# A change to a kernel

A Trainium2 kernel in raw Bass. Each change is traced through the code before it is run; then its result is given, and at the end why.

## The inputs

From the reference program:

~~~python
kernel_name = 'mk_adaln_d1_jaxref_r2_28e614'
~~~

The reference program's inputs, by name, type and shape:

~~~text
L0_attn_u: float32 [4, 1024, 2048]
L0_attn_Lambda_ri: float32 [64, 2]
L0_attn_p_ri: float32 [64, 2]
L0_attn_q_ri: float32 [64, 2]
L0_attn_Vc_ri: float32 [64, 64, 2]
L0_attn_Ct_ri: float32 [1, 64, 2]
L0_attn_Bp: float32 [64, 1]
L0_attn_D: float32 [1]
L0_attn_log_step: float32 [1]
L0_ffn_W: float32 [2048, 2048]
L0_ffn_bias: float32 [2048]
L0_ffn_A: float32 [16, 16, 2048]
L0_ffn_Bf: float32 [16, 2048, 16]
L0_ffn_coeffs: float32 [16]
L0_ffn_scales: float32 [16]
L0_c: float32 [4, 2048]
L0_wmod: float32 [2048, 12288]
~~~

## The kernel

This version passes the check below. Parts that the changes do not touch are left out, as marked.

~~~python
import math
from contextlib import ExitStack
import numpy as np
import concourse.bass as bass
from concourse import mybir
F32 = mybir.dt.float32
F32R = mybir.dt.float32r
ALU = mybir.AluOpType
ACT = mybir.ActivationFunctionType
AX = mybir.AxisListType
P = 128
D = 2048
ROWS = 4096
BATCH = 4
NB = D // P
G = 512
NG = ROWS // G
GPB = NG // BATCH
N_STATE = 64
NMOD = 6
SA, CA, GA, SB, CB, GB, GBIAS = range(NMOD + 1)
# ... lines 22 to 24 left out
ROUND = 1.5 * 2.0 ** 23
CONV_BANKS = 5
BANKS = 8
NE = 16 * 16
ER = NE // P
HALF = D // 2
HB = HALF // P
def semaphores(nc, ctx, names):
    return {n: ctx.enter_context(nc.semaphore(n)) for n in names.split()}
def scalar_of(t, b, c):
# ... lines 35 to 44 stand in the diff
    step((0, 0, 0))
    over_later_groups(eng, step)
def over_later_groups(eng, step):
    with eng.Fori(0, (NG - 2) // 2) as i:
        step((2 * i + 1, 1, i))
        step((2 * i + 2, 0, i + 1))
    step((NG - 1, 1, BATCH - 1))
def following(group):
    g, par, b = group
    if isinstance(g, int):
        return (g + 1, 1 - par, (g + 1) // GPB)
    return (g + 1, 1 - par, b + 1 if par == 1 else b)
def is_first(group):
    return isinstance(group[0], int) and group[0] == 0
def is_last(group):
    return isinstance(group[0], int) and group[0] == NG - 1
# ... lines 61 to 65 left out
SLICES = 4
SLICE = NB // SLICES
# ... lines 68 to 77 left out
KB = 1024
KH = D // 2
def w1_slot(n):
    slot = n % (W1_RING if n < NW1 // 2 else W1_SHORT)
# ... lines 82 to 84 left out
def phase_a(nc, io, keep):
    modT, S_hi, S_lo, ones, epsc = keep["modT"], keep["S_hi"], keep["S_lo"], keep["ones"], keep["eps"]
    with ExitStack() as ctx:
        sb = lambda n, s, d=F32: ctx.enter_context(nc.sbuf_tensor(n, s, d))
        base = nc.sbuf_base
        sb("a_slab", [P, 168 * KB // 4])
        at = lambda n, kib, s, d=F32: nc.alloc_sbuf_tensor_at(n, s, d, offset=base + int(kib * KB))
        X = [at(f"a_x{n}", 32 * n, [P, NB, G]) for n in range(2)]
        H = at("a_h", 64, [P, NB, G])
        h_hi = at("a_h_hi", 96, [P, NB, G], F32R)
        h_lo = at("a_h_lo", 128, [P, NB, G], F32R)
# ... lines 96 to 117 left out
        V = at("k_V", 138.875, [P, 2, 8])
# ... lines 119 to 129 left out
        stat = sb("a_stat", [P, 2, G])
        now = sb("a_now", [P, 2, NB])
# ... lines 132 to 136 left out
        bias = sb("m_bias", [P, NB])
        g1, g2 = (t[:].rearrange("p n b -> p (n b)").rearrange("p (b n) -> p b n", b=BATCH) for t in (ct, ce))
        conv = ctx.enter_context(nc.psum_tensor("a_conv", [P, CONV_BANKS, G], F32))
        mean = ctx.enter_context(nc.psum_tensor("a_mean", [P, G], F32))
        var = ctx.enter_context(nc.psum_tensor("a_var", [P, G], F32))
        mod = ctx.enter_context(nc.psum_tensor("m_mod", [P, SW], F32))
        s = semaphores(nc, ctx, "k_in k_b_ps k_chain k_sq_rdy k_sq2_rdy k_den k_R_rdy "
# ... lines 144 to 152 left out
        x_in = [semaphores(nc, ctx, " ".join(f"a_x_in{n}{c}" for c in range(NC))) for n in range(2)]
        x_in = [list(d.values()) for d in x_in]
        w1_in = list(semaphores(nc, ctx, " ".join(f"m_w1_in{n}" for n in range(W1_RING))).values())
        w2_in = list(semaphores(nc, ctx, " ".join(f"m_w2_in{n}" for n in range(W2_RING))).values())
        block = ctx.enter_context(nc.Block())
# ... lines 158 to 160 left out
        def _(sp):
            def load(group, c):
                g, par, _ = group
                sp.dma_start(X[par][:, c * CB4:(c + 1) * CB4, :],
                             of_group(io["x"], g, c * CB4, CB4)).then_inc(x_in[par][c], 16)
            def store(group, c):
                g, par, _ = group
                sp.wait_ge(s["a_x2_rdy"], NB * g + (c + 1) * CB4)
                sp.dma_start(of_group(io["x2"], g, c * CB4, CB4),
                             X[par][:, c * CB4:(c + 1) * CB4, :]).then_inc(s["a_x2_out"], 16)
            def store_stat(g):
                sp.wait_ge(s["a_stat_rdy"], g + 1)
                sp.dma_start(of_group(io["stat"], g, 0, 2), stat[:]).then_inc(s["a_stat_out"], 16)
            def tiles1(r):
                for k in range(NB):
                    n = NB * r + k
                    slot, _ = w1_slot(n)
                    if n >= W1_RING:
                        sp.wait_ge(s["m_w_used"], max(o for o in range(n) if w1_slot(o)[0] == slot) + 1)
                    for m in range(3):
                        sp.dma_start(w1[slot][m][:], io["wmod1"][m, r, k]).then_inc(w1_in[slot], 16)
            def tiles2(g, ks):
                for k in ks:
                    sp.wait_ge(s["m_w_used"], NW1 + NB * (g - 1) + max(k + 1 - W2_RING, 0))
# ... lines 185 to 187 left out
            def step(group):
                g = group[0]
                tiles = not is_last(group)
                if tiles:
                    tiles2(g, range(0, 4))
                store(group, 0)
                for c in range(NC):
                    if tiles:
                        tiles2(g, [4 + c])
                    if not is_last(group):
                        if c == 0:
                            sp.wait_ge(s["a_x2_out"], 16 * NC * g + 16)
                            sp.wait_ge(s["a_sum2"], (NB - 1) * (g - 1) + NB - 1)
                        sp.wait_ge(s["a_dev2"], NP2 * (g - 1) + 2 * (c + 1))
                        load(following(group), c)
                store(group, 1)
                store_stat(g - 1)
                if tiles:
                    tiles2(g, range(8, 13))
                store(group, 2)
                if tiles:
                    tiles2(g, range(13, NB))
                store(group, 3)
            first = (0, 0, 0)
            for dst, src in ((ct[:], io["cT"]), (ident[:], io["ident"]), (bias[:], io["biasT"]),
                             (ones[:], io["ones"]), (epsc[:], io["eps"])):
                sp.dma_start(dst, src).then_inc(s["m_in"], 16)
# ... lines 215 to 232 left out
        def _(pe):
            mm = nc.tensor.matmul
# ... lines 235 to 238 left out
            def cauchy_sums():
                pe.wait_ge(s["k_R_rdy"], 1)
                for h in range(2):
                    part = slice(64 * h, 64 * h + 64)
                    for j in range(NB):
                        out = conv[part, 4, 8 + 8 * j:16 + 8 * j]
                        mm(out, kt[4][part, j:KH:NB], V[part, 0, :], start=True, stop=False)
                        last = mm(out, kt[5][part, j:KH:NB], V[part, 1, :], start=False, stop=True)
# ... lines 247 to 256 left out
            def flip_strip():
                pe.wait_ge(s["k_strip_in"], 16)
                for n in range(4):
                    last = mm(conv[:, n, :], flip[:], strip[:, n * G:(n + 1) * G], start=True, stop=True)
                last.then_inc(s["k_strip_ps"], 1)
            def tile1(r, k):
# ... lines 263 to 265 left out
                slot, fills = w1_slot(n)
                pe.wait_ge(w1_in[slot], 48 * fills)
                for m in range(3):
                    last = mm(mod[32 * m:32 * m + BATCH, :], sl[:, k, :], w1[slot][m][:],
# ... lines 270 to 316 left out
            def step(group):
                g = group[0]
                for u, (j, a) in enumerate(UNITS):
                    if u == AT_MEAN2:
                        mean2(g - 1)
                    if u == AT_VAR2:
                        var2(g - 1)
                    if not is_last(group):
                        if u in AT_TILE:
                            tile2(g, AT_TILE.index(u))
                        if u == AT_MEAN1:
                            mean1(g + 1)
                        if u == AT_VAR1:
                            var1(g + 1)
                        if u == AT_TURN:
                            turn(SLICES + g, TURNS)
                    unit(g, j, a)
# ... lines 334 to 376 left out
        def _(dve):
# ... lines 378 to 472 left out
            def collect(rounds, used, n, cols):
                dve.wait_ge(s["m_w_used"], used)
                for m in range(n):
                    last = v.tensor_copy(rows[32 * m:32 * m + BATCH, 0:cols], mod[32 * m:32 * m + BATCH, 0:cols])
                last.then_inc(s["m_rows_rdy"], 1)
            def gate(dst, n):
                a, b = g1[:, :, 0:n], g2[:, :, 0:n]
                mlink = lambda ins: link(ins, "m_chain")
                v.tensor_scalar(a, dst, 0.0, 2.0, ALU.is_ge, mul)
                mlink(v.tensor_scalar(b, dst, -1.0, None, mul))
                v.tensor_scalar(a, a, -1.0, None, add)
                mlink(v.tensor_tensor(b, b, dst, ALU.max))
                mlink(v.tensor_scalar(b, b, 0.25, None, ALU.max))
                mlink(v.tensor_tensor(dst, a, b, mul))
            def slice_scalars(r):
                dve.wait_ge(s["m_turned"], r + 1)
                src = mod[:].rearrange("p (n q c) -> p n q c", n=SLICE, q=4)
                for m in range(3):
                    c0 = m * NB + r * SLICE
                    last = v.tensor_copy(modT[:, :, c0:c0 + SLICE], src[:, :, m, 0:BATCH].rearrange("p n b -> p b n"))
                last.then_inc(s["m_spread"], 1)
                dve.wait_ge(s["m_spread"], r + 1)
                comp = lambda m: modT[:, :, m * NB + r * SLICE:m * NB + (r + 1) * SLICE]
                v.tensor_scalar(comp(CA), comp(CA), 1.0, None, add).then_inc(s["m_slice_rdy"], 1)
                gate(comp(GA), SLICE)
            def sixth_scalars(group):
# ... lines 499 to 502 left out
                for n in range(TURNS):
                    dst = modT[:, :, bass.DynSlice((3 + i) * NB + (0 if par == 1 else NB // 2) + n, 4, TURNS)]
                    last = v.tensor_scalar(dst, src[:, n, :, 0:BATCH].rearrange("p q b -> p b q"), 1.0, None, mul)
                last.then_inc(s["m_spread"], 1)
            def finish_scalars():
                dve.wait_ge(s["m_spread"], SLICES + 6)
                comp = lambda m: modT[:, :, m * NB:(m + 1) * NB]
# ... lines 510 to 516 left out
            def epilogue(group, *js):
                g, par, b = group
                for j in js:
                    dve.wait_ge(s["a_conv_rdy"], NB * g + j + 1)
                    x = X[par][:, j, :]
                    v.scalar_tensor_tensor(x, conv[:, j % CONV_BANKS, :], scalar_of(modT, b, GA * NB + j), x,
                                           mul, add).then_inc(s["a_x2_rdy"], 1)
            def add_squares(g, n, rdy, chain):
                dve.wait_ge(rdy, NP2 * g + n + 1)
                t = sq[:, n % 2]
                if n == 0:
                    v.tensor_tensor(sqa[:], t[:, 0, :], t[:, 1, :], add).then_inc(chain, 1)
                    return
                base = (NB - 1) * g + 2 * n - 1
                dve.wait_ge(chain, base)
                v.tensor_tensor(sqa[:], sqa[:], t[:, 0, :], add).then_inc(chain, 1)
                dve.wait_ge(chain, base + 1)
                v.tensor_tensor(sqa[:], sqa[:], t[:, 1, :], add).then_inc(chain, 1)
            def variance2(group, ns):
                g, par, _ = group
# ... lines 537 to 549 left out
            def variance1(group, ns):
                g, par, _ = group
# ... lines 552 to 561 left out
            def finish2(g):
# ... lines 563 to 566 left out
                v.reciprocal(stat[:, 1, :], sqa[:]).then_inc(s["a_stat_rdy"], 1)
# ... lines 568 to 575 left out
            def step(group):
# ... lines 577 to 579 left out
                last = is_last(group)
# ... lines 581 to 621 left out
            first = (0, 0, 0)
# ... lines 623 to 650 left out
        def _(pool):
            v = nc.gpsimd
            def sum1(group, loads):
                g, par, _ = group
                if not is_first(group):
                    pool.wait_ge(s["a_mean1"], g)
                for n in range(1, NB):
                    if n == 1 or n % CB4 == 0:
                        pool.wait_ge(x_in[par][n // CB4], 16 * loads)
                    if n == 1:
                        v.tensor_tensor(acc1[:], X[par][:, 0, :], X[par][:, 1, :], ALU.add).then_inc(s["a_sum1"], 1)
                    else:
                        pool.wait_ge(s["a_sum1"], (NB - 1) * g + n - 1)
                        v.tensor_tensor(acc1[:], acc1[:], X[par][:, n, :], ALU.add).then_inc(s["a_sum1"], 1)
            def sum2(group, *js):
                g, par, _ = group
                for j in js:
                    pool.wait_ge(s["a_x2_rdy"], NB * g + j + 1)
                    if j == 0:
                        continue
                    if j == 1:
                        if not is_first(group):
                            pool.wait_ge(s["a_mean2"], g)
                        v.tensor_tensor(acc2[:], X[par][:, 0, :], X[par][:, 1, :], ALU.add).then_inc(s["a_sum2"], 1)
                    else:
                        pool.wait_ge(s["a_sum2"], (NB - 1) * g + j - 1)
                        v.tensor_tensor(acc2[:], acc2[:], X[par][:, j, :], ALU.add).then_inc(s["a_sum2"], 1)
            def low(g, blocks):
                for a in blocks:
                    pool.wait_ge(s["a_hi_rdy"], NB * g + a + 1)
                    v.tensor_tensor(h_lo[:, a, :], H[:, a, :], h_hi[:, a, :], ALU.subtract
                                    ).then_inc(s["a_lo_rdy"], 1)
            def step(group):
                g, par, b = group
                sum2(group, *range(0, 6))
                if not is_last(group):
                    sum1(following(group), b + 2 if par == 1 else b + 1)
                sum2(group, *range(6, NB - 1))
                if not is_last(group):
                    low(g + 1, range(0, 8))
                sum2(group, NB - 1)
                if not is_last(group):
                    low(g + 1, range(8, NB))
            first = (0, 0, 0)
# ... lines 695 to 704 stand in the diff
            low(1, range(8, NB))
            over_later_groups(pool, step)
        @block.scalar
        def _(act):
            def squares1(g, ns=range(NP2)):
                for n in ns:
                    act.wait_ge(s["a_dev1"], NP2 * g + n + 1)
                    if n >= 2:
                        act.wait_ge(s["a_sqa1"], (NB - 1) * g + 2 * (n - 2) + 1)
                    nc.scalar.activation(sq[:, n % 2], H[:, 2 * n:2 * n + 2, :], ACT.Square).then_inc(s["a_sq1_rdy"], 1)
# ... lines 715 to 718 left out
            def sigma(var_rdy, g, done):
                act.wait_ge(var_rdy, g + 1)
                nc.scalar.activation(sqa[:], var[:], ACT.Sqrt, bias=epsc[:, 0:1]).then_inc(done, 1)
            def high(g, a):
                act.wait_ge(s["a_h_rdy"], NB * g + a + 1)
                if not (isinstance(g, int) and g == 0):
                    if a < NB - 1:
                        act.wait_ge(s["a_hl_free"], (NB - 1) * (g - 1) + a + 1)
                    else:
                        act.wait_ge(s["a_conv_rdy"], NB * g)
                nc.scalar.activation(h_hi[:, a, :], H[:, a, :], ACT.Copy).then_inc(s["a_hi_rdy"], 1)
            def split(g, blocks, t):
                for n, a in enumerate(blocks):
                    act.wait_ge(s["a_u1"], NP2 * g + a // 2 + 1)
                    nc.scalar.activation(H[:, a, :], H[:, a, :], ACT.Identity, scale=t[:, CA * NB + a:CA * NB + a + 1],
                                         bias=t[:, SA * NB + a:SA * NB + a + 1]).then_inc(s["a_h_rdy"], 1)
                    if n:
                        high(g, a - 1)
# ... lines 737 to 743 stand in the diff
                g = group[0]
                squares1(g)
                sigma(s["a_var1"], g, s["a_sd1"])
                current(group)
                split(g, range(NB), now[:].rearrange("p m c -> p (m c)"))
            def step(group):
                g = group[0]
                squares2(g - 1)
                sigma(s["a_var2"], g - 1, s["a_sd2"])
                if not is_last(group):
                    prepare(following(group))
            for dst, src in ((scal[:, 0:1], io["log_step"].to_broadcast([P, 1])), (st[:], io["state"]),
                             (trig[0:64], io["trig"][0].partition_broadcast(64)),
                             (trig[64:128], io["trig"][1].partition_broadcast(64)),
                             (vc[:], io["vcT"]), (bp[:], io["bp"]), (cospj[:], io["cos_pj"]), (idft[:], io["idft"]),
# ... lines 759 to 761 left out
            nc.scalar.activation(ce[:], ct[:], ACT.Exp, scale=-1.0).then_inc(s["m_exp"], 1)
            act.wait_ge(s["k_zero_rdy"], 1)
            act.dma_start(io["kpad"][0:P].rearrange("(a b) -> a b", a=1), zero[:]).then_inc(s["k_out"], 16)
            act.wait_ge(s["k_in"], 16 * NK_IN)
            nc.scalar.activation(kt[2][:], trig[:, 0, :], ACT.Square, scale=st[:, 0:1]).then_inc(s["k_sq_rdy"], 1)
# ... lines 767 to 770 left out
            act.dma_start(io["kpad"][P:P + D].rearrange("(a b) -> a b", a=NB), KT[:]).then_inc(s["k_out"], 16)
            squares1(0, range(2, 4))
            act.wait_ge(s["k_out"], 32)
            src = io["kpad"][1:P + D]
            toeplitz = bass.AP(tensor=src.tensor, offset=src.offset, ap=[[1, P], [1, D]])
# ... lines 776 to 778 left out
            nc.scalar.activation(S_hi[:], conv[:, 0:4, :].rearrange("p b r -> p (b r)"), ACT.Copy).then_inc(s["k_hi"], 1)
            sigma(s["a_var1"], 0, s["a_sd1"])
            act.wait_ge(s["k_S_rdy"], 1)
            for r in range(SLICES):
                act.wait_ge(s["m_slice_rdy"], r + 1)
                if r == SLICES - 1:
                    act.wait_ge(s["m_w_used"], NW1)
                split(0, range(SLICE * r, SLICE * (r + 1)), modT[:, 0, :])
            prepare((1, 1, 0))
# ... lines 788 to 977 stand in the diff
                elif k < HL_RING - 1 and not is_first(group):
                    act.wait_ge(S["hl_free"], (NB - 1) * (g - 1) + NB + k - HL_RING + 1)
# ... lines 980 to 1038 stand in the diff
                        if k == NB - 1:
# ... lines 1040 to 1046 stand in the diff
        keep = {
            "modT": sb(top, "modT", [P, BATCH, (NMOD + 1) * NB]),
            "ones": sb(top, "ones", [P, P]),
            "eps": sb(top, "eps", [P, 1]),
        }
        with ExitStack() as conv:
            keep["S_hi"] = sb(conv, "S_hi", [P, D], F32R)
            keep["S_lo"] = sb(conv, "S_lo", [P, D], F32R)
            phase_a(nc, io, keep)
# ... lines 1056 to 1064 stand in the diff
    trig = np.stack([np.cos(theta), np.sin(theta)])
    trig[0, D // 2] = 0.0
    p, j, t1 = np.arange(P), np.arange(NB), np.arange(NB)
    t2 = np.arange(P)
    a = 2 * np.pi * np.outer(p, t2) / P + np.pi * p[:, None] / P
    u = (2 * np.pi * j[None, None, :] * t2[:, None, None] / D + np.pi * j[None, None, :] / D
         + 2 * np.pi * j[None, None, :] * t1[None, :, None] / NB)
    unroll = np.stack([np.cos(u), -np.sin(u)], axis=-1) / D
    return {
        "trig": trig.reshape(2, 2, D // 2).transpose(1, 0, 2),
# ... lines 1075 to 1082 left out
def kernel(**inputs):
    import concourse.bacc as bacc
    from concourse.bass_utils import run_bass_kernel_spmd
    A = {k.removeprefix("L0_"): np.asarray(v) for k, v in inputs.items()}
# ... lines 1087 to 1109 left out
    io = {n: nc.dram_tensor(f"in_{n}", a.shape, F32, kind="ExternalInput").ap() for n, a in arrays.items()}
    io["out"] = nc.dram_tensor("out", (NG, P, NB, G), F32, kind="ExternalOutput").ap()
    io["x2"] = nc.dram_tensor("x2_scratch", (NG, P, NB, G), F32).ap()
    io["stat"] = nc.dram_tensor("stat_scratch", (NG, P, 2, G), F32).ap()
    io["kpad"] = nc.dram_tensor("k_scratch", (P + D,), F32).ap()
# ... lines 1115 to 1118 left out
~~~

## The check

Each version is built for the chip and then run in the instruction-level simulator with its race detector on. The run must end, and the outputs must be finite and agree with the reference within bounds. A version can fail by a data race, a semaphore race, a deadlock, NaN or inf, wrong values, a read of memory that it has not written, or a refusal by the build. The simulator fills memory that was never written with NaN and refuses most reads of bytes that still belong to an earlier tile. The race detector takes semaphore waits and drains, with what follows from them, as order. Queue order serves between TensorE's matmuls and transposes, except in the row-tile case below; on another engine it does not order a compute instruction's write after an earlier compute instruction's read, whatever the distance. It also counts as data races, when nothing orders them, two engines on one PSUM bank and 32-partition quadrant, reads included; two matmuls from different row tiles of one tiling mode into one bank and quadrant; and two Pool instructions in which different Q7 cores both read or both write the same 16 partitions, the cores being counted from each operand's start partition. A wait on an engine's compute instruction covers its earlier compute instructions. Most reads of SBUF or PSUM bytes last written under another tensor's name are refused, padding included.

## Change 1, to the kernel above

~~~diff
--- before.py
+++ after.py
@@ -35,10 +35,10 @@
     if isinstance(b, int):
         return t[:, b, c:c + 1]
     return t[:, bass.ds(b, 1), c:c + 1].rearrange("p b c -> p (b c)")
-def entry_of(t, b, n):
+def entry_of(t, b, c, n):
     if isinstance(b, int):
-        return t[:, b, 0:n]
-    return t[:, bass.ds(b, 1), 0:n].rearrange("p b c -> p (b c)")
+        return t[:, b, c:c + n]
+    return t[:, bass.ds(b, 1), c:c + n].rearrange("p b c -> p (b c)")
 def of_group(t, g, b0, n):
     return t[bass.ds(g, 1), :, b0:b0 + n, :].rearrange("g p b r -> (g p) b r")
 def over_groups(eng, step):
@@ -695,10 +695,10 @@
             sum1(first, 1)
             for r in range(SLICES):
                 low(0, range(SLICE * r, SLICE * (r + 1)))
-                if r < SLICES - 1:
-                    sum2(first, *range(SLICE * r, SLICE * (r + 1)))
                 if r == SLICES - 2:
                     sum1(following(first), 1)
+                if r > 0:
+                    sum2(first, *range(SLICE * (r - 1), SLICE * r))
             sum2(first, 12, 13, 14)
             low(1, range(0, 8))
             sum2(first, 15)
@@ -737,7 +737,7 @@
                 high(g, blocks[-1])
             def current(group):
                 g, _, b = group
-                nc.scalar.activation(now[:].rearrange("p m c -> p (m c)"), entry_of(modT, b, 2 * NB), ACT.Copy
+                nc.scalar.activation(now[:].rearrange("p m c -> p (m c)"), entry_of(modT, b, 0, 2 * NB), ACT.Copy
                                      ).then_inc(s["a_now_rdy"], 1)
                 act.wait_ge(s["a_now_rdy"], g)
             def prepare(group):
@@ -788,190 +788,219 @@
             over_later_groups(act, step)
             squares2(NG - 1)
             sigma(s["a_var2"], NG - 1, s["a_sd2"])
-def phase_f(nc, io, keep, half):
-    W_hi, W_lo = keep["W_hi"], keep["W_lo"]
-    NT = NB * 2
-    RING = 4
+NT = NB * 2
+NH = NB // 2
+T_RING, HL_RING, O_RING = 4, 4, 4
+A_RING = 4
+PART = 4
+AHEAD = 3
+AT_FIRST = NT - 6
+AT_LOAD = 5
+def phases_f_b(nc, io, keep):
+    modT, W_hi, W_lo = keep["modT"], keep["W_hi"], keep["W_lo"]
     with ExitStack() as ctx:
-        nm = lambda n: f"f{half}_{n}"
-        sb = lambda n, s, d=F32: ctx.enter_context(nc.sbuf_tensor(nm(n), s, d))
-        wsc = sb("wsc", [P, 2, ER])
-        ws = sb("ws", [P, ER])
-        bf = sb("bf", [P, ER, HALF])
-        bf_hi = sb("bf_hi", [P, ER, HALF], F32R)
-        bf_lo = sb("bf_lo", [P, ER, HALF], F32R)
-        A = sb("A", [P, NB, ER, P])
-        A_hi = sb("A_hi", [P, 2, ER, P], F32R)
-        A_lo = sb("A_lo", [P, 2, ER, P], F32R)
-        W = sb("W", [P, RING, G])
-        ps = ctx.enter_context(nc.psum_tensor(nm("ps"), [P, BANKS, G], F32))
-        sems = {n: ctx.enter_context(nc.semaphore(nm(n))) for n in
-                "in A_in ws_rdy bf_sc bf_hi_rdy bf_lo_rdy A_hi_rdy A_lo_rdy ps_rdy sum_rdy hi_rdy lo_rdy".split()}
-        W_in = [ctx.enter_context(nc.semaphore(nm(f"W_in{n}"))) for n in range(RING)]
+        sb = lambda n, s, d=F32: ctx.enter_context(nc.sbuf_tensor(n, s, d))
+        base = nc.sbuf_base
+        sb("l_slab", [P, 76 * KB // 4])
+        at = lambda n, kib, s, d=F32: nc.alloc_sbuf_tensor_at(n, s, d, offset=base + int(kib * KB))
+        X2 = at("b_x2", 0, [P, NB, G])
+        T = at("b_t", 32, [P, T_RING, G])
+        h_hi = at("b_hi", 40, [P, HL_RING, G], F32R)
+        h_lo = at("b_lo", 48, [P, HL_RING, G], F32R)
+        stat = at("b_stat", 56, [P, GPB, 2, G])
+        O = at("b_o", 64, [P, O_RING, G])
+        bf_hi = [at(f"f{h}_bf_hi", 16 * (1 - h), [P, ER, HALF], F32R) for h in range(2)]
+        bf_lo = [at(f"f{h}_bf_lo", 16 * (1 - h) + 8, [P, ER, HALF], F32R) for h in range(2)]
+        bf = at("f_bf", 56, [P, HALF])
+        A_hi = at("f_A_hi", 60, [P, 2, ER, P], F32R)
+        A_lo = at("f_A_lo", 62, [P, 2, ER, P], F32R)
+        W = at("f_W", 64, [P, O_RING, G])
+        A = at("f_A", 72, [P, A_RING, ER, P])
+        now = sb("b_now", [P, GPB, (NMOD + 1 - SB) * NB])
+        wsc = sb("f_wsc", [P, 2, ER])
+        ws = sb("f_ws", [P, ER])
+        ps = ctx.enter_context(nc.psum_tensor("l_ps", [P, BANKS, G], F32))
+        def by_half(letter, names):
+            return [{n: ctx.enter_context(nc.semaphore(f"{letter}{h}_{n}")) for n in names.split()} for h in range(2)]
+        FS = by_half("f", "bf_in bf_sc bf_hi_rdy bf_lo_rdy A_hi_rdy A_lo_rdy ps_rdy sum_rdy hi_rdy lo_rdy "
+                          + " ".join(f"W_in{n} A_in{n}" for n in range(O_RING)))
+        BS = by_half("b", "now_rdy early_in late_in dev u h_rdy hi_rdy lo_rdy hl_free ps_rdy gated out_rdy "
+                          + " ".join(f"stored{n}" for n in range(O_RING))
+                          + " " + " ".join(f"stat_in{n}" for n in range(GPB)))
+        wsc_in = ctx.enter_context(nc.semaphore("f_wsc_in"))
+        ws_rdy = ctx.enter_context(nc.semaphore("f_ws_rdy"))
         block = ctx.enter_context(nc.Block())
+        feature = lambda half, k: (HB * (1 - half) + k) % NB
+        place = lambda half, k: (NH * half + k) % NB
+        FIRST = (0, 0, 0)
         @block.sync
         def _(sp):
-            sp.dma_start(wsc[:], io["wsc"]).then_inc(sems["in"], 16)
-            sp.dma_start(bf[:], io["bf"][half]).then_inc(sems["in"], 16)
-            sp.dma_start(A[:], io["A"]).then_inc(sems["A_in"], 16)
-            for n in range(NT):
-                d, c = divmod(n, 2)
-                if n >= RING:
-                    sp.wait_ge(sems["hi_rdy"], n - RING + 1)
-                    sp.wait_ge(sems["lo_rdy"], n - RING + 1)
-                sp.dma_start(W[:, n % RING, :], io["W"][half, d, :, c * G:(c + 1) * G]).then_inc(W_in[n % RING], 16)
-        @block.tensor
-        def _(pe):
-            pe.wait_ge(sems["bf_hi_rdy"], 1)
-            pe.wait_ge(sems["bf_lo_rdy"], 1)
-            for n in range(NT):
-                d, c = divmod(n, 2)
-                if c == 0:
-                    pe.wait_ge(sems["A_hi_rdy"], d + 1)
-                    pe.wait_ge(sems["A_lo_rdy"], d + 1)
-                if n >= BANKS:
-                    pe.wait_ge(sems["sum_rdy"], n - BANKS + 1)
-                out = ps[:, n % BANKS, :]
+            def load(half, group, k0, sem):
+                for k in range(k0, k0 + NH, PART):
+                    sp.dma_start(X2[:, place(half, k):place(half, k) + PART, :],
+                                 of_group(io["x2"], group[0], feature(half, k), PART)).then_inc(sem, 16)
+            def load_early(half, group):
+                g, par, _ = group
+                sp.dma_start(stat[:, par], of_group(io["stat"], g, 0, 2)).then_inc(BS[half][f"stat_in{par}"], 16)
+                load(half, group, 0, BS[half]["early_in"])
+            def load_A(half, d):
+                S = FS[half]
+                if d >= A_RING:
+                    sp.wait_ge(S["A_hi_rdy"], d - A_RING + 1)
+                    sp.wait_ge(S["A_lo_rdy"], d - A_RING + 1)
+                sp.dma_start(A[:, d % A_RING], io["A"][:, d]).then_inc(S[f"A_in{d % A_RING}"], 16)
+            def fold_inputs(half):
+                S = FS[half]
+                for d in range(A_RING):
+                    load_A(half, d)
                 for e in range(ER):
-                    cols = slice(c * G, (c + 1) * G)
-                    nc.tensor.matmul(out, A_hi[:, d % 2, e, :], bf_hi[:, e, cols], start=(e == 0), stop=False)
-                    nc.tensor.matmul(out, A_hi[:, d % 2, e, :], bf_lo[:, e, cols], start=False, stop=False)
-                    mm = nc.tensor.matmul(out, A_lo[:, d % 2, e, :], bf_hi[:, e, cols], start=False,
-                                          stop=(e == ER - 1))
-                mm.then_inc(sems["ps_rdy"], 1)
+                    if e == 0 and half > 0:
+                        sp.wait_ge(BS[half - 1]["u"], NB * (NG - 1))
+                    if e > 0:
+                        sp.wait_ge(S["bf_lo_rdy"], e)
+                    sp.dma_start(bf[:], io["bf"][half, :, e, :]).then_inc(S["bf_in"], 16)
+            def fold(half):
+                S = FS[half]
+                for d in range(NB):
+                    if d >= A_RING:
+                        load_A(half, d)
+                    if d == AT_LOAD:
+                        sp.wait_ge(S["bf_lo_rdy"], ER)
+                        if half > 0:
+                            sp.wait_ge(BS[half - 1]["out_rdy"], HB * NG)
+                        load_early(half, FIRST)
+                    for c in range(2):
+                        n = 2 * d + c
+                        slot = n % O_RING
+                        if n >= O_RING:
+                            sp.wait_ge(S["hi_rdy"], n - O_RING + 1)
+                            sp.wait_ge(S["lo_rdy"], n - O_RING + 1)
+                        elif half > 0:
+                            sp.wait_ge(BS[half - 1][f"stored{slot}"], 16 * NG * (HB // O_RING))
+                        sp.dma_start(W[:, slot, :], io["W"][half, d, :, c * G:(c + 1) * G]
+                                     ).then_inc(S[f"W_in{slot}"], 16)
+                sp.wait_ge(S["ps_rdy"], NT)
+                load(half, FIRST, NH, BS[half]["late_in"])
+            def step(half, group):
+                g, S = group[0], BS[half]
+                if not is_last(group):
+                    sp.wait_ge(S["dev"], NB * g + NH)
+                    load_early(half, following(group))
+                elif half == 0:
+                    fold_inputs(1)
+                for o in range(HB):
+                    sp.wait_ge(S["out_rdy"], HB * g + o + 1)
+                    sp.dma_start(of_group(io["out"], g, half * HB + o, 1), O[:, o % O_RING:o % O_RING + 1, :]
+                                 ).then_inc(S[f"stored{o % O_RING}"], 16)
+                if not is_last(group):
+                    load(half, following(group), NH, S["late_in"])
+            sp.dma_start(wsc[:], io["wsc"]).then_inc(wsc_in, 16)
+            fold_inputs(0)
+            for half in range(2):
+                fold(half)
+                over_groups(sp, lambda group: step(half, group))
+            for half in range(2):
+                for n in range(O_RING):
+                    sp.wait_ge(BS[half][f"stored{n}"], 16 * NG * (HB // O_RING))
         @block.vector
         def _(dve):
             v = nc.vector
-            dve.wait_ge(sems["in"], 32)
-            v.tensor_tensor(ws[:], wsc[:, 0, :], wsc[:, 1, :], ALU.mult).then_inc(sems["ws_rdy"], 1)
-            dve.wait_ge(sems["ws_rdy"], 1)
-            for e in range(ER):
-                v.tensor_scalar(bf[:, e, :], bf[:, e, :], ws[:, e:e + 1], None, ALU.mult).then_inc(sems["bf_sc"], 1)
-            dve.wait_ge(sems["bf_hi_rdy"], 1)
-            v.tensor_tensor(bf_lo[:], bf[:], bf_hi[:], ALU.subtract).then_inc(sems["bf_lo_rdy"], 1)
-            def a_low(d):
-                dve.wait_ge(sems["A_hi_rdy"], d + 1)
-                v.tensor_tensor(A_lo[:, d % 2], A[:, d], A_hi[:, d % 2], ALU.subtract).then_inc(sems["A_lo_rdy"], 1)
-            a_low(0)
-            a_low(1)
-            for n in range(NT):
-                d, c = divmod(n, 2)
-                dve.wait_ge(sems["ps_rdy"], n + 1)
-                dve.wait_ge(W_in[n % RING], 16 * (n // RING + 1))
-                v.tensor_tensor(W[:, n % RING, :], W[:, n % RING, :], ps[:, n % BANKS, :],
-                                ALU.add).then_inc(sems["sum_rdy"], 1)
-                if c == 1 and d + 2 < NB:
-                    a_low(d + 2)
-        @block.scalar
-        def _(act):
-            act.wait_ge(sems["bf_sc"], ER)
-            nc.scalar.activation(bf_hi[:], bf[:], ACT.Copy).then_inc(sems["bf_hi_rdy"], 1)
-            act.wait_ge(sems["A_in"], 16)
-            def a_high(d):
-                if d >= 2:
-                    act.wait_ge(sems["ps_rdy"], 2 * (d - 1))
-                nc.scalar.activation(A_hi[:, d % 2], A[:, d], ACT.Copy).then_inc(sems["A_hi_rdy"], 1)
-            a_high(0)
-            a_high(1)
-            for n in range(NT):
-                d, c = divmod(n, 2)
-                if c == 0 and d >= 1 and d + 1 < NB:
-                    a_high(d + 1)
-                act.wait_ge(sems["sum_rdy"], n + 1)
-                nc.scalar.activation(W_hi[:, d, c * G:(c + 1) * G], W[:, n % RING, :], ACT.Copy
-                                     ).then_inc(sems["hi_rdy"], 1)
-        @block.gpsimd
-        def _(pool):
-            for n in range(NT):
-                d, c = divmod(n, 2)
-                cols = slice(c * G, (c + 1) * G)
-                pool.wait_ge(sems["hi_rdy"], n + 1)
-                nc.gpsimd.tensor_tensor(W_lo[:, d, cols], W[:, n % RING, :], W_hi[:, d, cols],
-                                        ALU.subtract).then_inc(sems["lo_rdy"], 1)
-def phase_b(nc, io, keep, half):
-    modT, W_hi, W_lo = keep["modT"], keep["W_hi"], keep["W_lo"]
-    order = [(HB * (1 - half) + n) % NB for n in range(NB)]
-    T_RING, HL_RING, O_RING = 4, 4, 4
-    NH = NB // 2
-    PART = 4
-    AHEAD = 3
-    with ExitStack() as ctx:
-        nm = lambda n: f"b{half}_{n}"
-        sb = lambda n, s, d=F32: ctx.enter_context(nc.sbuf_tensor(nm(n), s, d))
-        X2 = sb("x2", [P, NB, G])
-        T = sb("t", [P, T_RING, G])
-        h_hi = sb("hi", [P, HL_RING, G], F32R)
-        h_lo = sb("lo", [P, HL_RING, G], F32R)
-        stat = sb("stat", [P, GPB, 2, G])
-        O = sb("o", [P, O_RING, G])
-        now = sb("now", [P, GPB, (NMOD + 1) * NB])
-        ps = ctx.enter_context(nc.psum_tensor(nm("ps"), [P, BANKS, G], F32))
-        S = {n: ctx.enter_context(nc.semaphore(nm(n))) for n in
-             "now_rdy early_in late_in dev u h_rdy hi_rdy lo_rdy hl_free ps_rdy gated out_rdy".split()}
-        stat_in = [ctx.enter_context(nc.semaphore(nm(f"stat_in{n}"))) for n in range(GPB)]
-        stored = [ctx.enter_context(nc.semaphore(nm(f"stored{n}"))) for n in range(O_RING)]
-        block = ctx.enter_context(nc.Block())
-        @block.sync
-        def _(sp):
-            def load(group, k0, sem):
-                for k in range(k0, k0 + NH, PART):
-                    sp.dma_start(X2[:, k:k + PART, :], of_group(io["x2"], group[0], order[k], PART)
-                                 ).then_inc(sem, 16)
-            def load_early(group):
-                g, par, _ = group
-                sp.dma_start(stat[:, par], of_group(io["stat"], g, 0, 2)).then_inc(stat_in[par], 16)
-                load(group, 0, S["early_in"])
-            def step(group):
-                g = group[0]
-                if not is_last(group):
-                    sp.wait_ge(S["dev"], NB * g + NH)
-                    load_early(following(group))
-                for o in range(HB):
-                    sp.wait_ge(S["out_rdy"], HB * g + o + 1)
-                    sp.dma_start(of_group(io["out"], g, half * HB + o, 1), O[:, o % O_RING:o % O_RING + 1, :]
-                                 ).then_inc(stored[o % O_RING], 16)
-                if not is_last(group):
-                    load(following(group), NH, S["late_in"])
-            load_early((0, 0, 0))
-            load((0, 0, 0), NH, S["late_in"])
-            over_groups(sp, step)
-            for n in range(O_RING):
-                sp.wait_ge(stored[n], 16 * NG * (HB // O_RING))
-        @block.vector
-        def _(dve):
-            v = nc.vector
-            def step(group):
+            def a_low(half, d):
+                S = FS[half]
+                dve.wait_ge(S["A_hi_rdy"], d + 1)
+                v.tensor_tensor(A_lo[:, d % 2], A[:, d % A_RING], A_hi[:, d % 2], ALU.subtract
+                                ).then_inc(S["A_lo_rdy"], 1)
+            def fold(half):
+                S = FS[half]
+                for e in range(ER):
+                    dve.wait_ge(S["bf_in"], 16 * (e + 1))
+                    v.tensor_scalar(bf[:], bf[:], ws[:, e:e + 1], None, ALU.mult).then_inc(S["bf_sc"], 1)
+                    dve.wait_ge(S["bf_hi_rdy"], e + 1)
+                    v.tensor_tensor(bf_lo[half][:, e, :], bf[:], bf_hi[half][:, e, :], ALU.subtract
+                                    ).then_inc(S["bf_lo_rdy"], 1)
+                if half > 0:
+                    dve.wait_ge(BS[half - 1]["u"], NB * NG)
+                a_low(half, 0)
+                a_low(half, 1)
+                for n in range(NT):
+                    d, c = divmod(n, 2)
+                    if n == AT_FIRST:
+                        normalize(half, FIRST, range(AHEAD))
+                    dve.wait_ge(S["ps_rdy"], n + 1)
+                    dve.wait_ge(S[f"W_in{n % O_RING}"], 16 * (n // O_RING + 1))
+                    v.tensor_tensor(W[:, n % O_RING, :], W[:, n % O_RING, :], ps[:, n % BANKS, :],
+                                    ALU.add).then_inc(S["sum_rdy"], 1)
+                    if c == 1 and d + 2 < NB:
+                        a_low(half, d + 2)
+            def normalize(half, group, ks):
                 g, par, b = group
+                S = BS[half]
                 loads = g // GPB + 1 if isinstance(g, int) else (b + 1)
-                for k in range(NB):
+                for k in ks:
                     n = NB * g + k
                     if k == 0:
-                        dve.wait_ge(stat_in[par], 16 * loads)
+                        dve.wait_ge(S[f"stat_in{par}"], 16 * loads)
                         dve.wait_ge(S["early_in"], 32 * (g + 1))
+                        if is_first(group) and half > 0:
+                            dve.wait_ge(BS[half - 1]["lo_rdy"], NB * NG)
                     if k == NH:
                         dve.wait_ge(S["late_in"], 32 * (g + 1))
                     if not (is_first(group) and k < T_RING):
                         dve.wait_ge(S["lo_rdy"], n - T_RING + 1)
                     t = T[:, k % T_RING, :]
-                    v.tensor_tensor(t, X2[:, k, :], stat[:, par, 0, :], ALU.subtract).then_inc(S["dev"], 1)
+                    v.tensor_tensor(t, X2[:, place(half, k), :], stat[:, par, 0, :], ALU.subtract).then_inc(S["dev"], 1)
                     dve.wait_ge(S["dev"], n + 1)
                     v.tensor_tensor(t, t, stat[:, par, 1, :], ALU.mult).then_inc(S["u"], 1)
-            over_groups(dve, step)
+            dve.wait_ge(wsc_in, 16)
+            v.tensor_tensor(ws[:], wsc[:, 0, :], wsc[:, 1, :], ALU.mult).then_inc(ws_rdy, 1)
+            dve.wait_ge(ws_rdy, 1)
+            for half in range(2):
+                fold(half)
+                normalize(half, FIRST, range(AHEAD, NB))
+                over_later_groups(dve, lambda group: normalize(half, group, range(NB)))
         @block.scalar
         def _(act):
-            def modulate(group, k):
+            comp = lambda m: (m - SB) * NB
+            def a_high(half, d):
+                S = FS[half]
+                act.wait_ge(S[f"A_in{d % A_RING}"], 16 * (d // A_RING + 1))
+                if d >= 2:
+                    act.wait_ge(S["ps_rdy"], 2 * (d - 1))
+                nc.scalar.activation(A_hi[:, d % 2], A[:, d % A_RING], ACT.Copy).then_inc(S["A_hi_rdy"], 1)
+            def fold_inputs(half):
+                S = FS[half]
+                for e in range(ER):
+                    act.wait_ge(S["bf_sc"], e + 1)
+                    nc.scalar.activation(bf_hi[half][:, e, :], bf[:], ACT.Copy).then_inc(S["bf_hi_rdy"], 1)
+                if half > 0:
+                    act.wait_ge(BS[half - 1]["u"], NB * NG)
+                a_high(half, 0)
+                a_high(half, 1)
+            def fold(half):
+                S = FS[half]
+                for n in range(NT):
+                    d, c = divmod(n, 2)
+                    if n == AT_FIRST:
+                        split(half, FIRST, range(AHEAD))
+                    if c == 0 and d >= 1 and d + 1 < NB:
+                        a_high(half, d + 1)
+                    act.wait_ge(S["sum_rdy"], n + 1)
+                    nc.scalar.activation(W_hi[:, d, c * G:(c + 1) * G], W[:, n % O_RING, :], ACT.Copy
+                                         ).then_inc(S["hi_rdy"], 1)
+            def modulate(half, group, k):
                 g, par, b = group
+                S = BS[half]
                 if k == 0:
-                    nc.scalar.activation(now[:, par, :], entry_of(modT, b, (NMOD + 1) * NB), ACT.Copy
+                    nc.scalar.activation(now[:, par, :], entry_of(modT, b, SB * NB, (NMOD + 1 - SB) * NB), ACT.Copy
                                          ).then_inc(S["now_rdy"], 1)
                     act.wait_ge(S["now_rdy"], g + 1)
                 act.wait_ge(S["u"], NB * g + k + 1)
                 t = T[:, k % T_RING, :]
-                nc.scalar.activation(t, t, ACT.Identity, scale=now[:, par, CB * NB + order[k]:CB * NB + order[k] + 1],
-                                     bias=now[:, par, SB * NB + order[k]:SB * NB + order[k] + 1]
-                                     ).then_inc(S["h_rdy"], 1)
-            def high(group, k):
-                g = group[0]
+                cb, sbias = comp(CB) + feature(half, k), comp(SB) + feature(half, k)
+                nc.scalar.activation(t, t, ACT.Identity, scale=now[:, par, cb:cb + 1],
+                                     bias=now[:, par, sbias:sbias + 1]).then_inc(S["h_rdy"], 1)
+            def high(half, group, k):
+                g, S = group[0], BS[half]
                 act.wait_ge(S["h_rdy"], NB * g + k + 1)
                 if k >= HL_RING:
                     act.wait_ge(S["hl_free"], (NB - 1) * g + k - HL_RING + 1)
@@ -980,59 +1009,105 @@
                 elif not is_first(group):
                     act.wait_ge(S["ps_rdy"], HB * g)
                 nc.scalar.activation(h_hi[:, k % HL_RING, :], T[:, k % T_RING, :], ACT.Copy).then_inc(S["hi_rdy"], 1)
-            def split(group, ks):
+            def split(half, group, ks):
                 for k in ks:
-                    modulate(group, k)
-                    high(group, k)
-            def gate(group, o):
+                    modulate(half, group, k)
+                    high(half, group, k)
+            def gate(half, group, o):
                 g, par, _ = group
+                S = BS[half]
                 blk = half * HB + o
                 act.wait_ge(S["ps_rdy"], HB * g + o + 1)
                 if not (is_first(group) and o < O_RING):
-                    act.wait_ge(stored[o % O_RING], 16 * ((HB // O_RING) * g + o // O_RING))
+                    act.wait_ge(S[f"stored{o % O_RING}"], 16 * ((HB // O_RING) * g + o // O_RING))
+                elif o == 0:
+                    act.wait_ge(FS[half]["lo_rdy"], NT)
                 nc.scalar.activation(O[:, o % O_RING, :], ps[:, o, :], ACT.Identity,
-                                     scale=now[:, par, GB * NB + blk:GB * NB + blk + 1],
-                                     bias=now[:, par, GBIAS * NB + blk:GBIAS * NB + blk + 1]
+                                     scale=now[:, par, comp(GB) + blk:comp(GB) + blk + 1],
+                                     bias=now[:, par, comp(GBIAS) + blk:comp(GBIAS) + blk + 1]
                                      ).then_inc(S["gated"], 1)
-            def step(group):
-                split(group, range(AHEAD, NB))
+            def step(half, group):
+                split(half, group, range(AHEAD, NB))
                 if not is_last(group):
-                    split(following(group), range(AHEAD))
+                    split(half, following(group), range(AHEAD))
+                elif half == 0:
+                    fold_inputs(1)
                 for o in range(HB):
-                    gate(group, o)
-            split((0, 0, 0), range(AHEAD))
-            over_groups(act, step)
+                    gate(half, group, o)
+            fold_inputs(0)
+            for half in range(2):
+                fold(half)
+                over_groups(act, lambda group: step(half, group))
         @block.gpsimd
         def _(pool):
-            def low(group, ks):
+            def fold(half):
+                S = FS[half]
+                for n in range(NT):
+                    d, c = divmod(n, 2)
+                    cols = slice(c * G, (c + 1) * G)
+                    if n == AT_FIRST:
+                        low(half, FIRST, range(AHEAD))
+                    pool.wait_ge(S["hi_rdy"], n + 1)
+                    nc.gpsimd.tensor_tensor(W_lo[:, d, cols], W[:, n % O_RING, :], W_hi[:, d, cols],
+                                            ALU.subtract).then_inc(S["lo_rdy"], 1)
+            def low(half, group, ks):
+                S = BS[half]
                 for k in ks:
                     pool.wait_ge(S["hi_rdy"], NB * group[0] + k + 1)
                     nc.gpsimd.tensor_tensor(h_lo[:, k % HL_RING, :], T[:, k % T_RING, :], h_hi[:, k % HL_RING, :],
                                             ALU.subtract).then_inc(S["lo_rdy"], 1)
-            def step(group):
-                low(group, range(AHEAD, NB))
+            def step(half, group):
+                S = BS[half]
+                low(half, group, range(AHEAD, NB))
                 if not is_last(group):
-                    low(following(group), range(AHEAD))
+                    low(half, following(group), range(AHEAD))
                 for o in range(HB):
                     pool.wait_ge(S["gated"], HB * group[0] + o + 1)
-                    nc.gpsimd.tensor_tensor(O[:, o % O_RING, :], O[:, o % O_RING, :], X2[:, NH + o, :],
+                    nc.gpsimd.tensor_tensor(O[:, o % O_RING, :], O[:, o % O_RING, :], X2[:, place(half, NH + o), :],
                                             ALU.add).then_inc(S["out_rdy"], 1)
-            low((0, 0, 0), range(AHEAD))
-            over_groups(pool, step)
+            for half in range(2):
+                fold(half)
+                over_groups(pool, lambda group: step(half, group))
         @block.tensor
         def _(pe):
             mm = nc.tensor.matmul
-            def step(group):
-                g = group[0]
+            def fold(half):
+                S = FS[half]
+                pe.wait_ge(S["bf_hi_rdy"], ER)
+                pe.wait_ge(S["bf_lo_rdy"], ER)
+                for n in range(NT):
+                    d, c = divmod(n, 2)
+                    if c == 0:
+                        pe.wait_ge(S["A_hi_rdy"], d + 1)
+                        pe.wait_ge(S["A_lo_rdy"], d + 1)
+                    if n >= BANKS:
+                        pe.wait_ge(S["sum_rdy"], n - BANKS + 1)
+                    elif half > 0:
+                        pe.wait_ge(BS[half - 1]["gated"], HB * (NG - 1) + n + 1)
+                    out = ps[:, n % BANKS, :]
+                    cols = slice(c * G, (c + 1) * G)
+                    hi, lo = bf_hi[half], bf_lo[half]
+                    for e in range(ER):
+                        mm(out, A_hi[:, d % 2, e, :], hi[:, e, cols], start=(e == 0), stop=False)
+                        mm(out, A_hi[:, d % 2, e, :], lo[:, e, cols], start=False, stop=False)
+                        last = mm(out, A_lo[:, d % 2, e, :], hi[:, e, cols], start=False, stop=(e == ER - 1))
+                    last.then_inc(S["ps_rdy"], 1)
+            def step(half, group):
+                g, S = group[0], BS[half]
                 for k in range(NB):
+                    if is_first(group):
+                        pe.wait_ge(FS[half]["lo_rdy"], 2 * (feature(half, k) + 1))
                     pe.wait_ge(S["hi_rdy"], NB * g + k + 1)
                     pe.wait_ge(S["lo_rdy"], NB * g + k + 1)
                     hi, lo = h_hi[:, k % HL_RING, :], h_lo[:, k % HL_RING, :]
                     for o in range(HB):
-                        if k == 0 and not is_first(group):
-                            pe.wait_ge(S["gated"], HB * (g - 1) + o + 1)
+                        if k == 0:
+                            if is_first(group):
+                                pe.wait_ge(FS[half]["sum_rdy"], NT - BANKS + o + 1)
+                            else:
+                                pe.wait_ge(S["gated"], HB * (g - 1) + o + 1)
                         cols = slice(o * P, (o + 1) * P)
-                        w_hi, w_lo = W_hi[:, order[k], cols], W_lo[:, order[k], cols]
+                        w_hi, w_lo = W_hi[:, feature(half, k), cols], W_lo[:, feature(half, k), cols]
                         mm(ps[:, o, :], w_hi, hi, start=(k == 0), stop=False)
                         mm(ps[:, o, :], w_hi, lo, start=False, stop=False)
                         last = mm(ps[:, o, :], w_lo, hi, start=False, stop=(k == NB - 1))
@@ -1040,7 +1115,9 @@
                             last.then_inc(S["ps_rdy"], 1)
                     if k < NB - 1:
                         last.then_inc(S["hl_free"], 1)
-            over_groups(pe, step)
+            for half in range(2):
+                fold(half)
+                over_groups(pe, lambda group: step(half, group))
 def build(nc, io):
     with ExitStack() as top:
         sb = lambda ctx, n, s, d=F32: ctx.enter_context(nc.sbuf_tensor(n, s, d))
@@ -1056,9 +1133,7 @@
         with ExitStack() as layer:
             keep["W_hi"] = sb(layer, "W_hi", [P, NB, HALF], F32R)
             keep["W_lo"] = sb(layer, "W_lo", [P, NB, HALF], F32R)
-            for half in range(2):
-                phase_f(nc, io, keep, half)
-                phase_b(nc, io, keep, half)
+            phases_f_b(nc, io, keep)
 def shape_tables():
     l = np.arange(D)
     theta = np.pi * l / D
~~~

### Trace

1. Hunks in order.
   - `entry_of` gains a start column `c`; its uses are `now` in phase A and in the last phase.
   - Pool prologue of phase A: `sum1(following(first), 1)` and the first-group `sum2` slices change places (`acc1`, `acc2`, `a_sum1`, `a_sum2`, `a_mean1`, `x_in`).
   - `current` passes column 0.
   - `phase_f` and `phase_b` become `phases_f_b`: one block for both halves, a 76 KiB slab with overlaid tensors, one eight-bank `l_ps`, semaphores per half, a four-slot ring for `A`, and group 0's first three blocks of normalizing work moved into the fold at `n == AT_FIRST`.
   - The remaining sub-hunks pass `half` through the engine programs; `build` calls `phases_f_b` once.

2. `entry_of`. `current` gives columns 0..31, the same bytes as before. The last phase gives `SB * NB` = 48 and n = (7 - 3) * 16 = 64, so columns 48..111 of a 112-column row. `now` is [128, 2, 64], and `comp(m)` subtracts `SB`. `comp(GBIAS) + 15` = 63, the last column. This closes.

3. Pool prologue. New order: `low` 0..3; `low` 4..7, `sum2` 0..3; `low` 8..11, `sum1` of group 1, `sum2` 4..7; `low` 12..15, `sum2` 8..11; then 12, 13, 14. `sum2` keeps ascending j, so the chain `(NB - 1) * g + j - 1` stays met in order. `sum1` of group 1 waits for `a_mean1` at 1 and for `x_in[1]`; neither is visibly produced from a later `sum2`. The PE and DVE prologue lines are left out, so nothing further is settled here. Nothing printed contradicts the order.

4. Slab bytes. `X2` 0..32 KiB, `T` 32..40, `h_hi` 40..48, `h_lo` 48..56, `stat` 56..64, `O` 64..72. Fold side: `bf_hi[0]` 16..24, `bf_lo[0]` 24..32, `bf_hi[1]` 0..8, `bf_lo[1]` 8..16, `bf` 56..60, `A_hi` 60..62, `A_lo` 62..64, `W` 64..72, `A` 4 * 2 * 128 * 4 = 4096 bytes at 72..76. All fit within 76 KiB.

5. Does the early load overwrite live fold data? Half 0 loads places 0..7 (0..16 KiB) while `bf_hi[0]` and `bf_lo[0]` occupy 16..32. `stat[:, 0]` covers `bf`, guarded by `sp.wait_ge(S["bf_lo_rdy"], ER)`. The late half waits `ps_rdy` at NT = 32, so the matmuls have finished. Half 1 mirrors this with places 8..15, after `out_rdy` at 64. The overlay closes.

6. Does half 1's input fold overwrite half 0's data? `bf` lies on `stat[:, 0]`, last read by group 6; the wait is `u` at 16 * 7 = 112. `bf_hi[1]` is written after `bf_sc`, whose DVE producer follows all of half 0's normalizing. `A_hi[1]` lies on `stat[:, 1]` and waits `u` at 128. `W` slots wait `stored` at 16 * 8 * 2 = 256. Each is ordered.

7. Banks. Half 0's first group waits `sum_rdy` at NT - 8 + o + 1 for bank o, so 25 for bank 0, the add of n = 24, which is that bank's last. Half 1's fold waits `gated` at 56 + n + 1 before writing bank n. PE and the readers are separated.

8. Fold, first trips. `a_high(0)` and `a_high(1)` bring `A_hi_rdy` to 2; DVE runs `a_low(0)` and `a_low(1)`. At n = 1 DVE ends the trip with `a_low(2)`, which does `dve.wait_ge(S["A_hi_rdy"], d + 1)`, that is 3. The Activation engine at n = 2 (d = 1, c = 0) runs `a_high(2)` after having met `sum_rdy` at 2 in trip 1, and `ps_rdy` at 2. It raises `A_hi_rdy` to 3. So DVE's tail of trip 2d - 1 depends on Activation's head of trip 2d.

9. A middle trip. DVE at the end of n = 11 (d = 5) runs `a_low(7)`, waiting for 8. Activation at n = 12 (d = 6) runs `a_high(7)`, the eighth increment. Ring slot 7 % 4 = 3 was loaded after `A_hi_rdy` and `A_lo_rdy` reached 4. It proceeds.

10. The trip at `AT_FIRST = NT - 6`, which is 26: can the inserted first-group work disturb that dependence? n = 26 has d = 13, c = 0.
    - Activation has run `a_high` for d = 0..13, the last at n = 24, so `A_hi_rdy` = 14. Trip 25 meets `sum_rdy` at 26. Trip 26 starts with `split(half, FIRST, range(AHEAD))`, and only then comes `a_high(half, d + 1)`, that is `a_high(14)`, the fifteenth increment.
    - In `split`, `modulate` at k = 0 writes `now`, meets its own `now_rdy` at 1, then executes `act.wait_ge(S["u"], NB * g + k + 1)`: `u` of half 0 at 1.
    - DVE performs the add of n = 25, raising `sum_rdy` to 26. Then c = 1 and d + 2 = 14 < 16, so it calls `a_low(half, 14)`, which waits for `A_hi_rdy` at 15.
    - `normalize(half, FIRST, range(AHEAD))`, the only place that first raises `u`, stands at the head of DVE's trip 26, behind that wait.

11. Could another increment break this circle? `A_hi_rdy` is raised only in `a_high`, and the only call with d = 14 stands behind `split` on Activation. `BS[0]["u"]` is raised only in `normalize`, and its first call for half 0 is at n = 26. Each half has its own semaphore dictionary, so no other half supplies a count. The counter therefore stays at 14 against a wait for 15, and `u` stays at 0 against a wait for 1. Each engine executes its own instruction stream, so neither waiting engine reaches its later instruction.

12. What do the others do then? Pool at n = 26 stops in `low` on half 0's `hi_rdy` at 1, which comes from `high` after `modulate`. PE finishes n = 27 (d = 13) at most and stops at d = 14 on `A_hi_rdy` at 15. SP's W loads are held by `hi_rdy` and `lo_rdy`. No engine frees another.

13. Other ends. `gate` at o = 0 of the first group waits `FS[half]["lo_rdy"]` at 32 before writing `O` over `W`. Half 1's first `T` write waits `lo_rdy` at 128 of half 0. Half 1's first `h_hi` write comes after Activation met `ps_rdy` at 64 in the last `gate`. These guards are adequate, though half 1 is never reached.

14. Weighing. Memory overlays, banks and dynamic columns show no unordered access in the printed lines. The circle of step 10 does not depend on timing: Activation needs `u` before giving `A_hi_rdy` = 15, and DVE needs that 15 before giving `u`. It is met in half 0's fold at n = 26 on every schedule. The forecast is a hang there, with no output of the last phase completed.

Verdict before the run: it deadlocks (chance of passing: 2 in 100).

### Result

The version deadlocked.

~~~text
DeadlockException: Deadlock detected!
simulate(): machine quiescent with 24 timeline(s) still parked — deadlock:
  core 0 I-10439: parked on SemWait { wait: SyncWait { sync_type: semaphore, id: 176, ant_name: Some("f0_A_hi_rdy"), wait_mode: sem_ge_imm, wait_value: Some(15), wait_reg: None }, receive_overhead_ns: 12 }
  core 0 I-6313: parked on SemWait { wait: SyncWait { sync_type: semaphore, id: 180, ant_name: Some("f0_hi_rdy"), wait_mode: sem_ge_imm, wait_value: Some(27), wait_reg: None }, receive_overhead_ns: 0 }
  core 0 I-7069: parked on SemWait { wait: SyncWait { sync_type: semaphore, id: 176, ant_name: Some("f0_A_hi_rdy"), wait_mode: sem_ge_imm, wait_value: Some(15), wait_reg: None }, receive_overhead_ns: 7 }
  core 0 I-8071: parked on SemWait { wait: SyncWait { sync_type: semaphore, id: 212, ant_name: Some("b0_u"), wait_mode: sem_ge_imm, wait_value: Some(1), wait_reg: None }, receive_overhead_ns: 8 }
  core 0 I-9516: parked on SemWait { wait: SyncWait { sync_type: semaphore, id: 214, ant_name: Some("b0_hi_rdy"), wait_mode: sem_ge_imm, wait_value: Some(1), wait_reg: None }, receive_overhead_ns: 35 }
[cut]
~~~

## Trying a fix

Step 10 found it. I-10439 and I-7069 are parked on f0_A_hi_rdy at 15, I-8071 on b0_u at 1; b0_hi_rdy at 1 and f0_hi_rdy at 27 follow. The rest is cut. The repair raises A_hi_rdy to 15 before Activation waits for u. Other printed insertions lack this inversion.

~~~diff
--- before.py
+++ after.py
@@ -981,8 +981,8 @@
                 for n in range(NT):
                     d, c = divmod(n, 2)
+                    if c == 0 and d >= 1 and d + 1 < NB:
+                        a_high(half, d + 1)
                     if n == AT_FIRST:
                         split(half, FIRST, range(AHEAD))
-                    if c == 0 and d >= 1 and d + 1 < NB:
-                        a_high(half, d + 1)
                     act.wait_ge(S["sum_rdy"], n + 1)
                     nc.scalar.activation(W_hi[:, d, c * G:(c + 1) * G], W[:, n % O_RING, :], ACT.Copy
~~~

`a_high(half, 14)` needs `ps_rdy` at 26 and the fourth load of ring slot 2, neither of which depends on `split`. DVE can then finish `a_low(14)` and enter `normalize`, which raises `u`. No instruction, count or byte of memory is added. The risk is a race further on, in the handover to group 0 or in half 1, which the hang kept from running; the printed waits there appear sufficient. Chance of passing: 86 in 100.

The patched version passed the check.

The run confirms that the swap removes the circle and that no second fault which the check finds lay behind it; the patched version was not run on a chip. The patch cures the fault: `a_high(half, 14)` now precedes the wait for `u`. It adds no wait and keeps the first-group work inside the fold, so no part of the change is given up. The printed code shows no other place to mend.

## Why change 1 failed

The rule that decides the case is that each engine runs its own instruction stream, as the Trainium skill's architecture page says. An increment that stands behind an unmet wait on its engine is therefore not given until that wait is met, however ready its own inputs are.

Before the change the two kinds of work could not meet in this way. `phase_f` and `phase_b` were separate blocks, and the fold's trips on the Activation engine waited only for the fold's own semaphores. A chip would hang too; not run there.

The trace in hindsight. The forecast was right. Steps 8, 10 and 11 decided it, and step 12's Pool wait appears in the message as well.

Step 5 holds too, "Half 1 mirrors this with places 8..15, after `out_rdy` at 64" included: that wait is in `fold(1)`, those places span 16 to 32 KiB, clear of `bf_hi[1]` and `bf_lo[1]` at 0 to 16, and half 1's `late_in` load covers places 0 to 7, where these two lie, only after `ps_rdy` at 32.

Step 3 rested partly on left-out prologue lines; the patched version keeps that order and passed. Half 1, which step 13 could judge only from the code, was reached in that run.

To carry over. When one engine's per-trip loop gains a block that waits on another engine, check whether the other engine needs, directly or through further engines, an increment placed after that block before it can release the block.
